# Startup work split, weight-ready handshake and Vector-engine step order in the hand-synchronised attention and FFN kernel

A Trainium2 kernel in raw Bass, reviewed for correctness before it was run.

## The reference

~~~python
import numpy as np
import jax
import jax.numpy as jnp
def _softmax(x, axis=-1):
    return jax.nn.softmax(x, axis=axis)
def _gelu(x):
    return jax.nn.gelu(x, approximate=True)
def _silu(x):
    return jax.nn.silu(x)
def _sigmoid(x):
    return jax.nn.sigmoid(x)
def _layernorm(x, axis=-1, eps=1e-05):
    m = jnp.mean(x, axis=axis, keepdims=True)
    v = jnp.var(x, axis=axis, keepdims=True)
    return (x - m) / jnp.sqrt(v + eps)
def _scatter_add(tgt, idx, src, axis=0):
    return tgt.at[idx].add(src)
def _segment_sum(src, seg, n):
    return jax.ops.segment_sum(src, seg, n)
kernel_name = 'mk_xattn_ffn_d1_seqx_r2_9a7529'
def setup_inputs(seed: int=0):
    np.random.seed(seed)
    _w = jnp.asarray
    def _rec_inputs():
        import jax
        import jax.numpy as jnp
        _rk = jax.random.key(seed)
        x = -0.0003929 + 0.9999 * jax.random.normal(jax.random.fold_in(_rk, 1), (4, 1024, 512), jnp.float32)
        _lenS = 1024 - jax.random.randint(jax.random.fold_in(_rk, 7), (4,), 0, max(1, 1024 // 4) + 1, jnp.int32)
        _lenS2 = 1024 - jax.random.randint(jax.random.fold_in(_rk, 8), (4,), 0, max(1, 1024 // 4) + 1, jnp.int32)
        _ctx_1024P = jax.random.normal(jax.random.fold_in(_rk, 11), (4, 16, 512), jnp.float32)
        _ctx_1024c = jax.random.dirichlet(jax.random.fold_in(_rk, 511), 0.3 * jnp.ones((16,), jnp.float32), (4, 1024))
        _ctx_1024t = jnp.einsum('bsk,bkd->bsd', _ctx_1024c, _ctx_1024P)
        _ctx_1024t = _ctx_1024t * jax.lax.rsqrt(jnp.mean(jnp.square(_ctx_1024t)) + 1e-12) * 0.953939
        ctx_1024 = 2.81802e-05 + 1.00001 * (_ctx_1024t + 0.3 * jax.random.normal(jax.random.fold_in(_rk, 611), (4, 1024, 512), jnp.float32))
        return (x, ctx_1024)
    x, ctx_1024 = _rec_inputs()
    def _L0_xattn_setup():
        import jax, jax.numpy as jnp
        import numpy as np
        B, L, D = (4, 2048, 512)
        key = jax.random.key(seed)
        k1, k2 = jax.random.split(key)
        Q = jax.random.normal(k1, (B, L, D), dtype=jnp.float32)
        K = jax.random.normal(k2, (B, L, D), dtype=jnp.float32)
        return {'Q': Q, 'K': K}
    _L0_xattn_all = _L0_xattn_setup()
    _L0_xattn_in = {k: v for k, v in _L0_xattn_all.items() if k in ()}
    del _L0_xattn_all
    def _L0_ffn_setup():
        import jax, jax.numpy as jnp
        import numpy as np
        IN_FEATURES = 512
        ACT_BITS = 4
        def _hadamard(size: int) -> np.ndarray:
            h = np.array([[1.0]], dtype=np.float64)
            while h.shape[0] < size:
                h = np.block([[h, h], [h, -h]])
            return (h / np.sqrt(size)).astype(np.float32)
        def _quantize_activations(x, bits=ACT_BITS):
            pos = 2 ** (bits - 1) - 1
            neg = 2 ** (bits - 1)
            scale = jnp.clip(jnp.max(jnp.abs(jax.lax.stop_gradient(x)), axis=-1, keepdims=True), 1e-05) / pos
            q = jnp.clip(jnp.round(x / scale), -neg, pos) * scale
            return x + jax.lax.stop_gradient(q - x)
        def _ternary_quantize_ste(w):
            scale = jnp.clip(jnp.mean(jnp.abs(jax.lax.stop_gradient(w)), axis=1, keepdims=True), 1e-05)
            n = w / scale
            tern = jnp.where(n > 0.5, 1.0, jnp.where(n < -0.5, -1.0, 0.0))
            q = tern * scale
            return w + jax.lax.stop_gradient(q - w)
        key = jax.random.key(seed)
        k1, k2 = jax.random.split(key)
        x = jax.random.normal(k1, (8, 4096, IN_FEATURES), dtype=jnp.float32)
        bound = 1.0 / np.sqrt(IN_FEATURES)
        weight = jax.random.uniform(k2, (512, IN_FEATURES), dtype=jnp.float32, minval=-bound, maxval=bound)
        return {'x': x, 'weight': weight}
    _L0_ffn_all = _L0_ffn_setup()
    _L0_ffn_in = {k: v for k, v in _L0_ffn_all.items() if k in ('weight',)}
    del _L0_ffn_all
    return {'x': x, 'ctx_1024': ctx_1024, 'L0_ffn_weight': _L0_ffn_in['weight']}
def reference(x, ctx_1024, L0_ffn_weight):
    import jax
    import jax.numpy as jnp
    def _L0_xattn_ref(Q, K):
        import jax, jax.numpy as jnp
        import numpy as np
        B, L, D = (4, 2048, 512)
        scores = jnp.einsum('btd,bsd->bts', K, K)
        Lq = Q.shape[1]
        mask = jnp.tril(jnp.ones((Lq, Lq), dtype=scores.dtype))
        scores = scores * mask[None, :, :]
        Q_proj = jnp.einsum('bts,bsd->btd', scores, Q)
        return Q + Q_proj
    def _L0_ffn_ref(x, weight):
        import jax, jax.numpy as jnp
        import numpy as np
        IN_FEATURES = 512
        ACT_BITS = 4
        def _hadamard(size: int) -> np.ndarray:
            h = np.array([[1.0]], dtype=np.float64)
            while h.shape[0] < size:
                h = np.block([[h, h], [h, -h]])
            return (h / np.sqrt(size)).astype(np.float32)
        def _quantize_activations(x, bits=ACT_BITS):
            pos = 2 ** (bits - 1) - 1
            neg = 2 ** (bits - 1)
            scale = jnp.clip(jnp.max(jnp.abs(jax.lax.stop_gradient(x)), axis=-1, keepdims=True), 1e-05) / pos
            q = jnp.clip(jnp.round(x / scale), -neg, pos) * scale
            return x + jax.lax.stop_gradient(q - x)
        def _ternary_quantize_ste(w):
            scale = jnp.clip(jnp.mean(jnp.abs(jax.lax.stop_gradient(w)), axis=1, keepdims=True), 1e-05)
            n = w / scale
            tern = jnp.where(n > 0.5, 1.0, jnp.where(n < -0.5, -1.0, 0.0))
            q = tern * scale
            return w + jax.lax.stop_gradient(q - w)
        H = jnp.asarray(_hadamard(IN_FEATURES))
        xh = x @ H
        xq = _quantize_activations(xh)
        wq = _ternary_quantize_ste(weight)
        return jnp.einsum('bsi,oi->bso', xq, wq)
    x = x + _L0_xattn_ref(_layernorm(x, axis=-1), ctx_1024)
    x = x + _L0_ffn_ref(_layernorm(x, axis=-1), L0_ffn_weight)
    return x
_drawn_inputs = setup_inputs
def setup_inputs(seed=0):
    import zlib
    import numpy as np
    out = dict(_drawn_inputs(seed))
    spreads = {}
    factors = {'L0_ffn_weight': 200.0}
    for name, (base, spread) in spreads.items():
        noise = np.random.default_rng([zlib.crc32(name.encode()), seed]).standard_normal(out[name].shape)
        drawn = base * np.exp(spread * noise) if base else spread * noise
        out[name] = jnp.asarray(drawn.astype(out[name].dtype))
    for name, factor in factors.items():
        out[name] = (out[name] * factor).astype(out[name].dtype)
    return out
~~~

## The kernel before

This version passed the check below.

~~~python
from contextlib import ExitStack
import concourse.bass as bass
from concourse import mybir
ALU = mybir.AluOpType
ACT = mybir.ActivationFunctionType
AX_X = mybir.AxisListType.X
F32 = mybir.dt.float32
F32R = mybir.dt.float32r
BF16 = mybir.dt.bfloat16
P = 128
B, L, D = 4, 1024, 512
NT = L // P
NC = D // P
HALF = L // 2
HT = NT // 2
EPS = 1e-5
QPOS, QNEG = 7.0, -8.0
QMIN = 1e-5
ROUND = 1.5 * 2.0**23
CONSTS = 3 * 16
ITEMS = [("s0", j) for j in range(HT)] + [("s1", j) for j in range(NT)]
NI = len(ITEMS)
SLOTS = NT + 2
FRONT_A = [[(0, 5), (0, 6)], [(0, 7)], [(0, 9)], [(0, 10)], [(0, 11)], [], [], [],
           [(1, 0)], [(1, 2), (1, 3)]]
FRONT_B = [[], [(0, 8)], [], [], [], [], [], [],
           [(1, 1)], [(1, 4)]]
EARLY = 5
UNITS = [[], [], [], [0], [1], [2, 3], [4, 5], [6, 7], [], []]
NU = 2 * NC
AHEAD = 2
SECOND_PART = 5
STATS_AHEAD = 4
def score_span(kind, j):
    low, high = (0, HALF) if kind == "s0" else (HALF, L)
    return max(low, P * j), high
def score_base(kind, j):
    return sum(score_span(kind, i)[1] - score_span(kind, i)[0] for i in range(j))
def has_diagonal(kind, j):
    return score_span(kind, j)[0] == P * j
def diagonals_before(b, k):
    return NT * b + sum(has_diagonal(*ITEMS[i]) for i in range(k))
def build(nc, x_in, ctx_in, w_in, ident_in, had_in, mask_in, out):
    with ExitStack() as stack:
        def sb(name, shape, dt=F32):
            return stack.enter_context(nc.sbuf_tensor(name, shape, dt))
        def sem(name):
            return stack.enter_context(nc.semaphore(name))
        def bank(name):
            return stack.enter_context(nc.psum_tensor(name, [P, D], F32))
        ps_item = [bank(f"ps_item{i}") for i in range(2)]
        ps_att = [bank(f"ps_att{i}") for i in range(2)]
        ps_ut = bank("ps_ut")
        ps_had = bank("ps_had")
        ps_qt = bank("ps_qt")
        ps_ffn = bank("ps_ffn")
        ident = sb("ident", [P, P])
        ident_r = sb("ident_r", [P, P], F32R)
        had = sb("had", [P, P])
        had_r = sb("had_r", [P, P], F32R)
        mask = sb("mask", [P, P])
        mean_scales = sb("mean_scales", [P, 2])
        minus_half = sb("minus_half", [P, 1])
        round_up = sb("round_up", [P, 1])
        round_down = sb("round_down", [P, 1])
        eps = sb("eps", [P, 2])
        ones = sb("ones", [P, P])
        w_raw = sb("w_raw", [P, NC, D])
        w_part = sb("w_part", [P, NC, D])
        w_thr = sb("w_thr", [P, D])
        w_below = sb("w_below", [P, NC, D], BF16)
        w_t = sb("w_t", [P, NC, D], BF16)
        w_row = sb("w_row", [P, D])
        kt_raw = sb("kt_raw", [P, NC, L])
        kt_hi = sb("kt_hi", [P, NC, L], F32R)
        kt_lo = sb("kt_lo", [P, NC, L], F32R)
        x_raw = sb("x_raw", [P, NT, D])
        q_hi = sb("q_hi", [P, NT, D], F32R)
        q_lo = sb("q_lo", [P, NT, D], F32R)
        n_half = {"s0": score_base("s0", HT), "s1": score_base("s1", NT)}
        a_hi = {h: sb(f"a_hi_{h}", [P, n], F32R) for h, n in n_half.items()}
        a_lo = {h: sb(f"a_lo_{h}", [P, n], F32R) for h, n in n_half.items()}
        q_full = sb("q_full", [P, 2, D])
        z = sb("z", [P, 4, D])
        pairs = sb("pairs", [P, 2, NC, P])
        u = sb("u", [P, 2, NC, P])
        ut_hi = sb("ut_hi", [P, D], F32R)
        ut_lo = sb("ut_lo", [P, D], F32R)
        junk = sb("junk", [P, D])
        v = sb("v", [P, D])
        qt = sb("qt", [P, NC, P], BF16)
        y = sb("y", [P, 4, D])
        bn = sb("bn", [P, NT, 6])
        mv = sb("mv", [P, NT, 2])
        var_eps = sb("var_eps", [P, NT])
        rstd = sb("rstd", [P, NT])
        z_sum = sb("z_sum", [P, NT])
        z_mean = sb("z_mean", [P, NT, 2])
        z_sq = sb("z_sq", [P, NT])
        z_sq_eps = sb("z_sq_eps", [P, NT])
        z_rstd = sb("z_rstd", [P, NT])
        h_max = sb("h_max", [P, NT])
        h_top = sb("h_top", [P, NT])
        h_inv = sb("h_inv", [P, NT])
        q_inv = sb("q_inv", [P, NT])
        q_scale = sb("q_scale", [P, NT])
        const_in = sem("const_in")
        weight_in = sem("weight_in")
        kt_in = [sem(f"kt_in{n}") for n in range(NU)]
        x_in_sem = [sem(f"x_in{j}") for j in range(NT)]
        stored = [sem(f"stored{i}") for i in range(4)]
        item_done = sem("item_done")
        att_done = sem("att_done")
        ut_done = sem("ut_done")
        had_done = sem("had_done")
        qt_done = sem("qt_done")
        ffn_done = sem("ffn_done")
        w_sum_done = sem("w_sum_done")
        kt_hi_done = sem("kt_hi_done")
        w_abs_done = sem("w_abs_done")
        item_hi = sem("item_hi")
        q_hi_done = sem("q_hi_done")
        sq_done = sem("sq_done")
        ut_hi_done = sem("ut_hi_done")
        v_done = sem("v_done")
        qt_copied = sem("qt_copied")
        ones_done = sem("ones_done")
        dve_const = sem("dve_const")
        kt_lo_done = [sem(f"kt_lo_done{half}") for half in range(2)]
        masked = sem("masked")
        item_lo = sem("item_lo")
        bn_done = sem("bn_done")
        mv_done = sem("mv_done")
        q_done = sem("q_done")
        z_done = sem("z_done")
        z_mean_done = sem("z_mean_done")
        u0_done = sem("u0_done")
        ut_lo_done = sem("ut_lo_done")
        max_done = sem("max_done")
        top_done = sem("top_done")
        inv_done = sem("inv_done")
        q_inv_done = sem("q_inv_done")
        clipped = sem("clipped")
        y_scaled = sem("y_scaled")
        w_row_done = sem("w_row_done")
        w_thr_done = sem("w_thr_done")
        w_below_done = sem("w_below_done")
        w_t_done = sem("w_t_done")
        pool_const = sem("pool_const")
        var_eps_done = sem("var_eps_done")
        rstd_done = sem("rstd_done")
        q_lo_done = sem("q_lo_done")
        pairs_done = sem("pairs_done")
        u_done = sem("u_done")
        z_eps_done = sem("z_eps_done")
        z_rstd_done = sem("z_rstd_done")
        y_done = sem("y_done")
        w_over_done = sem("w_over_done")
        kt_chunks = ctx_in.rearrange("b (c p) t -> p (b c) t", p=P)
        x_rows = x_in.rearrange("b (j p) d -> p (b j) d", p=P)
        out_rows = out.rearrange("b (j p) d -> p (b j) d", p=P)
        def f32(ap):
            return ap.bitcast(F32)
        def unit(n):
            half, c = divmod(n, NC)
            return c, slice(HALF * half, HALF * half + HALF)
        def item_parts(k):
            kind, j = ITEMS[k]
            ps = ps_item[k % 2]
            first, end = score_span(kind, j)
            at = score_base(kind, j)
            cols = slice(at, at + end - first)
            return ps[:, 0:end - first], a_hi[kind][:, cols], a_lo[kind][:, cols]
        block = stack.enter_context(nc.Block())
        @block.sync
        def _(sp):
            def load_kt(b, n):
                c, rows = unit(n)
                sp.dma_start(kt_raw[:, c:c + 1, rows], kt_chunks[:, bass.ds(NC * b + c, 1), rows]).then_inc(kt_in[n], 16)
            def load_x(b, j):
                sp.dma_start(x_raw[:, j:j + 1, :], x_rows[:, bass.ds(NT * b + j, 1), :]).then_inc(x_in_sem[j], 16)
            def batch(b, last):
                for s in range(SLOTS):
                    if not last and s < 2:
                        for n in range(NC * s, NC * s + NC):
                            sp.wait_ge(kt_lo_done[s], NC * b + n % NC + 1)
                            load_kt(b + 1, n)
                    if not last and s < NT:
                        sp.wait_ge(z_done, NT * b + s + 1)
                        load_x(b + 1, s)
                    if s >= 3:
                        i = s - 3
                        sp.wait_ge(y_done, NT * b + i + 1)
                        sp.dma_start(out_rows[:, bass.ds(NT * b + i, 1), :], y[:, i % 4:i % 4 + 1, :]).then_inc(
                            stored[i % 4], 16)
                i = NT - 1
                sp.wait_ge(y_done, NT * b + i + 1)
                sp.dma_start(out_rows[:, bass.ds(NT * b + i, 1), :], y[:, i % 4:i % 4 + 1, :]).then_inc(
                    stored[i % 4], 16)
            for n in range(NC):
                load_kt(0, n)
            sp.dma_start(ident[:], ident_in).then_inc(const_in, 16)
            sp.dma_start(had[:], had_in).then_inc(const_in, 16)
            sp.dma_start(mask[:], mask_in).then_inc(const_in, 16)
            load_x(0, 0)
            sp.dma_start(w_raw[:], w_in.rearrange("(c p) o -> p c o", p=P)).then_inc(weight_in, 16)
            for n in range(NC, NU):
                load_kt(0, n)
            for j in range(1, NT):
                load_x(0, j)
            with sp.Fori(0, B - 1) as b:
                batch(b, False)
            batch(B - 1, True)
            for i in range(4):
                sp.wait_ge(stored[i], 16 * B * NT // 4)
        @block.tensor
        def _(pe):
            def item(b, k):
                kind, j = ITEMS[k]
                ps = ps_item[k % 2]
                pe.wait_ge(kt_lo_done[0], NC * b + NC)
                if kind == "s1":
                    pe.wait_ge(kt_lo_done[1], NC * b + NC)
                if not (isinstance(b, int) and b == 0 and k < 2):
                    pe.wait_ge(item_lo, NI * b + k - 1)
                first, end = score_span(kind, j)
                n = end - first
                steps = [(c, l, r) for l, r in ((kt_hi, kt_hi), (kt_hi, kt_lo), (kt_lo, kt_hi)) for c in range(NC)]
                for n_step, (c, l, r) in enumerate(steps):
                    last = nc.tensor.matmul(ps[:, 0:n], l[:, c, P * j:P * j + P], r[:, c, first:end],
                                            start=(n_step == 0), stop=(n_step == len(steps) - 1 and first != P * j))
                if first == P * j:
                    last = nc.tensor.matmul(ps[:, 0:P], ident_r[:], ident_r[:], start=False, stop=True)
                last.then_inc(item_done, 1)
            def attention(b, i, steps):
                kind = "s0" if i < HT else "s1"
                if steps[0] == 0:
                    pe.wait_ge(item_lo, NI * b + max(ITEMS.index((kind, j)) for j in range(i + 1)) + 1)
                    pe.wait_ge(q_lo_done, NT * b + i + 1)
                    pe.wait_ge(q_hi_done, NT * b + i + 1)
                for n in range(*steps):
                    j = n // 3
                    at = score_base(kind, j) + P * i - score_span(kind, j)[0]
                    l, r = ((a_hi, q_hi), (a_hi, q_lo), (a_lo, q_hi))[n % 3]
                    last = nc.tensor.matmul(ps_att[i % 2][:], l[kind][:, at:at + P], r[:, j, :],
                                            start=(n == 0), stop=(n == 3 * i + 2))
                if n == 3 * i + 2:
                    last.then_inc(att_done, 1)
            def transpose_u(b, i):
                pe.wait_ge(u_done, NT * b + i + 1)
                pe.wait_ge(u0_done, NT * b + i + 1)
                for c in range(NC):
                    last = nc.tensor.transpose(ps_ut[:, P * c:P * c + P], u[:, i % 2, c, :], ident[:])
                last.then_inc(ut_done, 1)
            def hadamard(b, i):
                pe.wait_ge(ut_lo_done, NT * b + i + 1)
                for c in range(NC):
                    cols = slice(P * c, P * c + P)
                    nc.tensor.matmul(ps_had[:, cols], ut_hi[:, cols], had_r[:], start=True, stop=False)
                    last = nc.tensor.matmul(ps_had[:, cols], ut_lo[:, cols], had_r[:], start=False, stop=True)
                last.then_inc(had_done, 1)
            def transpose_q(b, i):
                pe.wait_ge(clipped, NT * b + i + 1)
                for c in range(NC):
                    last = nc.tensor.transpose(ps_qt[:, P * c:P * c + P], v[:, P * c:P * c + P], ident[:])
                last.then_inc(qt_done, 1)
            def ffn(b, i):
                pe.wait_ge(qt_copied, NT * b + i + 1)
                pe.wait_ge(y_scaled, NT * b + i)
                for c in range(NC):
                    last = nc.tensor.matmul(ps_ffn[:], qt[:, c, :], w_t[:, c, :], start=(c == 0), stop=(c == NC - 1))
                last.then_inc(ffn_done, 1)
            def front(b, items, last):
                for off, k in items:
                    if not (last and off):
                        item(b + off, k)
            def batch(b, last):
                for s in range(SLOTS):
                    total = 3 * (s + 1)
                    first = total if s == 0 else total - SECOND_PART if 2 <= s < NT else 0
                    if s == 0:
                        attention(b, s, (0, first))
                    front(b, FRONT_A[s], last)
                    if s and first:
                        attention(b, s, (0, first))
                    if 1 <= s <= NT:
                        transpose_u(b, s - 1)
                    if s >= 2:
                        transpose_q(b, s - 2)
                    front(b, FRONT_B[s], last)
                    if 0 < s < NT:
                        attention(b, s, (first, total))
                    if s >= 2:
                        ffn(b, s - 2)
                    if 1 <= s <= NT:
                        hadamard(b, s - 1)
            pe.wait_ge(dve_const, 2)
            item(0, 0)
            pe.wait_ge(ones_done, 1)
            for c in range(NC):
                pe.wait_ge(w_abs_done, c + 1)
                last = nc.tensor.matmul(ps_ffn[:], ones[:], w_part[:, c, :], start=(c == 0), stop=(c == NC - 1))
            last.then_inc(w_sum_done, 1)
            for k in range(1, EARLY):
                item(0, k)
            pe.wait_ge(w_row_done, 1)
            pe.wait_ge(w_t_done, NC)
            with pe.Fori(0, B - 1) as b:
                batch(b, False)
            batch(B - 1, True)
        @block.scalar
        def _(act):
            def split_kt(b, n):
                c, rows = unit(n)
                if not (isinstance(b, int) and b == 0):
                    act.wait_ge(item_done, NI * (b - 1) + (NI if n >= NC else NI - HT))
                act.wait_ge(kt_in[n], 16 * b + 16)
                nc.scalar.copy(kt_hi[:, c, rows], kt_raw[:, c, rows]).then_inc(kt_hi_done, 1)
            def item(b, k):
                ps, hi, _ = item_parts(k)
                if has_diagonal(*ITEMS[k]):
                    act.wait_ge(masked, diagonals_before(b, k) + 1)
                else:
                    act.wait_ge(item_done, NI * b + k + 1)
                nc.scalar.copy(hi, ps).then_inc(item_hi, 1)
            def values_hi(b, i):
                act.wait_ge(q_done, NT * b + i + 1)
                nc.scalar.copy(q_hi[:, i, :], q_full[:, i % 2, :]).then_inc(q_hi_done, 1)
            def square(b, i):
                act.wait_ge(z_mean_done, NT * b + i + 1)
                nc.scalar.activation(junk[:], z[:, i % 4, :], ACT.Square, bias=z_mean[:, i, 0:1],
                                     accum_out=z_sq[:, i:i + 1]).then_inc(sq_done, 1)
            def split_u(b, i):
                act.wait_ge(ut_done, NT * b + i + 1)
                nc.scalar.copy(ut_hi[:], ps_ut[:]).then_inc(ut_hi_done, 1)
            def quantise(b, i):
                act.wait_ge(q_inv_done, NT * b + i + 1)
                nc.scalar.activation(v[:], ps_had[:], ACT.Identity, bias=round_up[:],
                                     scale=q_inv[:, i:i + 1]).then_inc(v_done, 1)
            def copy_qt(b, i):
                act.wait_ge(qt_done, NT * b + i + 1)
                nc.scalar.activation(qt[:], ps_qt[:].rearrange("p (c t) -> p c t", c=NC), ACT.Identity,
                                     bias=round_down[:]).then_inc(qt_copied, 1)
            def front(b, items, last):
                for off, k in items:
                    if not (last and off):
                        item(b + off, k)
            def batch(b, last):
                for s in range(SLOTS):
                    if 1 <= s <= NT:
                        square(b, s - 1)
                    if s >= 2:
                        quantise(b, s - 2)
                    front(b, FRONT_A[s], last)
                    if 1 <= s <= NT:
                        split_u(b, s - 1)
                    if s >= 2:
                        copy_qt(b, s - 2)
                    if s + AHEAD < NT:
                        values_hi(b, s + AHEAD)
                    if s >= NT and not last:
                        values_hi(b + 1, s - NT)
                    front(b, FRONT_B[s], last)
                    if not last:
                        for n in UNITS[s]:
                            split_kt(b + 1, n)
            for n in range(NC):
                split_kt(0, n)
            act.wait_ge(weight_in, 16)
            for c in range(NC):
                nc.scalar.activation(w_part[:, c, :], w_raw[:, c, :], ACT.Abs).then_inc(w_abs_done, 1)
            values_hi(0, 0)
            for n in range(NC, NU):
                split_kt(0, n)
            item(0, 0)
            item(0, 1)
            values_hi(0, 1)
            for k in range(2, EARLY):
                item(0, k)
            act.wait_ge(pool_const, 5)
            with act.Fori(0, B - 1) as b:
                batch(b, False)
            batch(B - 1, True)
        @block.vector
        def _(dve):
            def split_kt(b, n):
                c, rows = unit(n)
                dve.wait_ge(kt_hi_done, NU * b + n + 1)
                nc.vector.tensor_tensor(kt_lo[:, c, rows], kt_raw[:, c, rows], f32(kt_hi[:, c, rows]),
                                        ALU.subtract).then_inc(kt_lo_done[n // NC], 1)
            def mask_item(b, k):
                if has_diagonal(*ITEMS[k]):
                    ps = item_parts(k)[0]
                    dve.wait_ge(item_done, NI * b + k + 1)
                    nc.vector.tensor_tensor(ps[:, 0:P], ps[:, 0:P], mask[:], ALU.mult).then_inc(masked, 1)
            def split_item(b, k):
                ps, hi, lo = item_parts(k)
                dve.wait_ge(item_hi, NI * b + k + 1)
                nc.vector.tensor_tensor(lo, ps, f32(hi), ALU.subtract).then_inc(item_lo, 1)
            def item(b, k):
                mask_item(b, k)
                split_item(b, k)
            def statistics(b, i):
                dve.wait_ge(x_in_sem[i], 16 * b + 16)
                nc.vector.bn_stats(bn[:, i, :], x_raw[:, i, :])
            def mean_variance(i):
                nc.vector.bn_aggr(mv[:, i, :], bn[:, i, :]).then_inc(mv_done, 1)
            def values(b, i):
                dve.wait_ge(rstd_done, NT * b + i + 1)
                if not (isinstance(b, int) and b == 0 and i < 2):
                    dve.wait_ge(q_lo_done, NT * b + i - 1)
                nc.vector.tensor_scalar(q_full[:, i % 2, :], x_raw[:, i, :], mv[:, i, 0:1], rstd[:, i:i + 1],
                                        ALU.subtract, ALU.mult).then_inc(q_done, 1)
            def residual(b, i):
                dve.wait_ge(att_done, NT * b + i + 1)
                nc.vector.scalar_tensor_tensor(out=z[:, i % 4, :], in0=ps_att[i % 2][:], scalar=1.0, in1=x_raw[:, i, :],
                                               op0=ALU.mult, op1=ALU.add,
                                               accum_out=z_sum[:, i:i + 1]).then_inc(z_done, 1)
                dve.wait_ge(z_done, NT * b + i + 1)
                nc.vector.tensor_scalar(z_mean[:, i, :], mean_scales[:], z_sum[:, i:i + 1], None,
                                        ALU.mult).then_inc(z_mean_done, 1)
            def first_chunk(b, i):
                dve.wait_ge(pairs_done, 2 * (NT * b + i) + 1)
                dve.wait_ge(z_mean_done, NT * b + i + 1)
                nc.vector.scalar_tensor_tensor(out=u[:, i % 2, 0, :], in0=pairs[:, i % 2, 0, :],
                                               scalar=z_mean[:, i, 1:2], in1=pairs[:, i % 2, 1, :],
                                               op0=ALU.subtract, op1=ALU.add).then_inc(u0_done, 1)
            def split_u(b, i):
                dve.wait_ge(ut_hi_done, NT * b + i + 1)
                nc.vector.tensor_tensor(ut_lo[:], ps_ut[:], f32(ut_hi[:]), ALU.subtract).then_inc(ut_lo_done, 1)
            def row_scale(b, i):
                at = slice(i, i + 1)
                dve.wait_ge(had_done, NT * b + i + 1)
                nc.vector.tensor_reduce(h_max[:, at], ps_had[:], AX_X, ALU.max,
                                        apply_absolute_value=True).then_inc(max_done, 1)
                dve.wait_ge(max_done, NT * b + i + 1)
                dve.wait_ge(z_rstd_done, NT * b + i + 1)
                nc.vector.tensor_scalar(h_top[:, at], h_max[:, at], z_rstd[:, at], QMIN, ALU.mult,
                                        ALU.max).then_inc(top_done, 1)
                dve.wait_ge(top_done, NT * b + i + 1)
                nc.vector.reciprocal(h_inv[:, at], h_top[:, at]).then_inc(inv_done, 1)
                nc.vector.tensor_scalar(q_scale[:, at], h_top[:, at], 1.0 / QPOS, None, ALU.mult)
                dve.wait_ge(inv_done, NT * b + i + 1)
                nc.vector.tensor_scalar(q_inv[:, at], h_inv[:, at], z_rstd[:, at], QPOS, ALU.mult,
                                        ALU.mult).then_inc(q_inv_done, 1)
            def clip(b, i):
                dve.wait_ge(v_done, NT * b + i + 1)
                nc.vector.tensor_scalar(v[:], v[:], ROUND + QNEG, ROUND + QPOS, ALU.max, ALU.min).then_inc(clipped, 1)
            def scale_ffn(b, i):
                dve.wait_ge(ffn_done, NT * b + i + 1)
                dve.wait_ge(stored[i % 4], 16 * (2 * b + i // 4))
                nc.vector.scalar_tensor_tensor(out=y[:, i % 4, :], in0=ps_ffn[:], scalar=q_scale[:, i:i + 1],
                                               in1=w_row[:], op0=ALU.mult, op1=ALU.mult).then_inc(y_scaled, 1)
            def front(b, items, last):
                for off, k in items:
                    if not (last and off):
                        item(b + off, k)
            def batch(b, last):
                for s in range(SLOTS):
                    i = s + STATS_AHEAD
                    if s == 0:
                        residual(b, s)
                    if s >= 2:
                        row_scale(b, s - 2)
                    if s >= 3:
                        scale_ffn(b, s - 3)
                    if 1 <= s <= NT:
                        first_chunk(b, s - 1)
                    if 0 < s and i < NT:
                        statistics(b, i)
                    elif 0 < s <= NT and not last:
                        statistics(b + 1, i - NT)
                    if 2 <= s < SLOTS - 1:
                        clip(b, s - 2)
                    if s < SLOTS - 1:
                        front(b, FRONT_A[s], last)
                    else:
                        (_, k0), (_, k1) = FRONT_A[s]
                        if not last:
                            mask_item(b + 1, k0)
                        clip(b, s - 2)
                        if not last:
                            split_item(b + 1, k0)
                            item(b + 1, k1)
                    if 1 <= s <= NT:
                        split_u(b, s - 1)
                    if s + AHEAD < NT:
                        values(b, s + AHEAD)
                    if s >= NT and not last:
                        values(b + 1, s - NT)
                    front(b, FRONT_B[s], last)
                    if not last:
                        for n in UNITS[s]:
                            split_kt(b + 1, n)
                    if 0 < s < NT:
                        residual(b, s)
                    if (0 < s and i < NT) or (NT <= i <= NT + STATS_AHEAD and not last):
                        mean_variance(i % NT)
                scale_ffn(b, NT - 1)
            nc.vector.memset(mean_scales[:, 0:1], -1.0 / D)
            nc.vector.memset(mean_scales[:, 1:2], NC / D)
            nc.vector.memset(ones[:], 1.0).then_inc(ones_done, 1)
            for n in range(NC):
                split_kt(0, n)
            dve.wait_ge(const_in, CONSTS)
            nc.vector.tensor_copy(ident_r[:], ident[:]).then_inc(dve_const, 1)
            nc.vector.tensor_copy(had_r[:], had[:]).then_inc(dve_const, 1)
            def first_statistics(i):
                dve.wait_ge(x_in_sem[i], 16)
                nc.vector.bn_stats(bn[:, i, :], x_raw[:, i, :]).then_inc(bn_done, 1)
                dve.wait_ge(bn_done, i + 1)
                mean_variance(i)
            first_statistics(0)
            values(0, 0)
            item(0, 0)
            first_statistics(1)
            dve.wait_ge(w_sum_done, 1)
            nc.vector.tensor_scalar(w_row[:], ps_ffn[:], 1.0 / D, QMIN, ALU.mult, ALU.max).then_inc(w_row_done, 1)
            dve.wait_ge(w_row_done, 1)
            nc.vector.tensor_scalar(w_thr[:], w_row[:], 0.5, None, ALU.mult).then_inc(w_thr_done, 1)
            values(0, 1)
            item(0, 1)
            def below(c):
                nc.vector.scalar_tensor_tensor(out=w_below[:, c, :], in0=w_raw[:, c, :], scalar=-1.0, in1=w_thr[:],
                                               op0=ALU.mult, op1=ALU.is_gt).then_inc(w_below_done, 1)
            def ternary(c):
                dve.wait_ge(w_below_done, c + 1)
                dve.wait_ge(w_over_done, c + 1)
                nc.vector.scalar_tensor_tensor(out=w_t[:, c, :], in0=w_part[:, c, :], scalar=0.0, in1=w_below[:, c, :],
                                               op0=ALU.is_gt, op1=ALU.subtract).then_inc(w_t_done, 1)
            dve.wait_ge(w_thr_done, 1)
            below(0)
            below(1)
            item(0, 2)
            below(2)
            below(3)
            item(0, 3)
            ternary(0)
            first_statistics(2)
            ternary(1)
            first_statistics(3)
            ternary(2)
            item(0, 4)
            ternary(3)
            first_statistics(4)
            with dve.Fori(0, B - 1) as b:
                batch(b, False)
            batch(B - 1, True)
        @block.gpsimd
        def _(pool):
            def norm(b, i):
                at = slice(i, i + 1)
                pool.wait_ge(mv_done, NT * b + i + 1)
                nc.gpsimd.tensor_tensor(var_eps[:, at], mv[:, i, 1:2], eps[:, 0:1], ALU.add).then_inc(var_eps_done, 1)
                pool.wait_ge(var_eps_done, NT * b + i + 1)
                nc.gpsimd.tensor_tensor(rstd[:, at], var_eps[:, at], minus_half[:], ALU.pow).then_inc(rstd_done, 1)
            def values_lo(b, i):
                pool.wait_ge(q_hi_done, NT * b + i + 1)
                nc.gpsimd.tensor_tensor(q_lo[:, i, :], q_full[:, i % 2, :], f32(q_hi[:, i, :]),
                                        ALU.subtract).then_inc(q_lo_done, 1)
            def butterflies(b, i):
                r = i % 2
                pool.wait_ge(z_done, NT * b + i + 1)
                lower, upper = z[:, i % 4, 0:2 * P], z[:, i % 4, 2 * P:4 * P]
                p = pairs[:, r, :, :].rearrange("p c t -> p (c t)")
                nc.gpsimd.tensor_tensor(p[:, 0:2 * P], lower, upper, ALU.add).then_inc(pairs_done, 1)
                nc.gpsimd.tensor_tensor(p[:, 2 * P:4 * P], lower, upper, ALU.subtract).then_inc(pairs_done, 1)
                pool.wait_ge(pairs_done, 2 * (NT * b + i) + 2)
                nc.gpsimd.tensor_tensor(u[:, r, 2, :], pairs[:, r, 2, :], pairs[:, r, 3, :], ALU.add)
                both = pairs[:, r, :, :].rearrange("p (g h) t -> p g h t", h=2)
                to = u[:, r, :, :].rearrange("p (g h) t -> p g h t", h=2)
                nc.gpsimd.tensor_tensor(to[:, :, 1, :], both[:, :, 0, :], both[:, :, 1, :], ALU.subtract).then_inc(u_done, 1)
            def norm_z(b, i):
                at = slice(i, i + 1)
                pool.wait_ge(sq_done, NT * b + i + 1)
                nc.gpsimd.tensor_tensor(z_sq_eps[:, at], z_sq[:, at], eps[:, 1:2], ALU.add).then_inc(z_eps_done, 1)
                pool.wait_ge(z_eps_done, NT * b + i + 1)
                nc.gpsimd.tensor_tensor(z_rstd[:, at], z_sq_eps[:, at], minus_half[:], ALU.pow).then_inc(z_rstd_done, 1)
            def add_z(b, i):
                pool.wait_ge(y_scaled, NT * b + i + 1)
                nc.gpsimd.tensor_tensor(y[:, i % 4, :], y[:, i % 4, :], z[:, i % 4, :], ALU.add).then_inc(y_done, 1)
            def batch(b, last):
                for s in range(SLOTS):
                    if 1 <= s <= NT:
                        butterflies(b, s - 1)
                        norm_z(b, s - 1)
                    if s + AHEAD < NT:
                        norm(b, s + AHEAD)
                    if s >= NT and not last:
                        norm(b + 1, s - NT)
                    if s + 1 < NT:
                        values_lo(b, s + 1)
                    if s == SLOTS - 1 and not last:
                        values_lo(b + 1, 0)
                    if s >= 3:
                        add_z(b, s - 3)
                add_z(b, NT - 1)
            nc.gpsimd.memset(minus_half[:], -0.5).then_inc(pool_const, 1)
            nc.gpsimd.memset(round_up[:], ROUND).then_inc(pool_const, 1)
            nc.gpsimd.memset(round_down[:], -ROUND).then_inc(pool_const, 1)
            nc.gpsimd.memset(eps[:, 0:1], EPS).then_inc(pool_const, 1)
            nc.gpsimd.memset(eps[:, 1:2], D * EPS).then_inc(pool_const, 1)
            pool.wait_ge(pool_const, 5)
            norm(0, 0)
            values_lo(0, 0)
            for n in range(NC, NU):
                c, rows = unit(n)
                pool.wait_ge(kt_hi_done, n + 1)
                nc.gpsimd.tensor_tensor(kt_lo[:, c, rows], kt_raw[:, c, rows], f32(kt_hi[:, c, rows]),
                                        ALU.subtract).then_inc(kt_lo_done[1], 1)
            norm(0, 1)
            pool.wait_ge(w_thr_done, 1)
            for c in range(NC):
                nc.gpsimd.tensor_tensor(w_part[:, c, :], w_raw[:, c, :], w_thr[:], ALU.subtract).then_inc(w_over_done, 1)
            with pool.Fori(0, B - 1) as b:
                batch(b, False)
            batch(B - 1, True)
def kernel(x, ctx_1024, L0_ffn_weight):
    import numpy as np
    import concourse.bacc as bacc
    from concourse import mybir as mb
    from concourse.bass_utils import run_bass_kernel_spmd
    had = np.ones((1, 1), np.float32)
    while had.shape[0] < P:
        had = np.block([[had, had], [had, -had]])
    arrays = {
        "x_dram": np.ascontiguousarray(x),
        "ctx_dram": np.ascontiguousarray(np.transpose(ctx_1024, (0, 2, 1))),
        "weight_dram": np.ascontiguousarray(np.transpose(L0_ffn_weight)),
        "ident_dram": np.eye(P, dtype=np.float32),
        "had_dram": np.ascontiguousarray(had, dtype=np.float32),
        "mask_dram": np.triu(np.ones((P, P), np.float32)),
    }
    nc = bacc.Bacc("TRN2", target_bir_lowering=False, num_devices=1)
    args = [nc.dram_tensor(n, a.shape, mb.dt.from_np(a.dtype), kind="ExternalInput").ap() for n, a in arrays.items()]
    out = nc.dram_tensor("out_dram", (B, L, D), mb.dt.float32, kind="ExternalOutput").ap()
    build(nc, *args, out)
    r = run_bass_kernel_spmd(nc, [arrays], core_ids=[0])
    return r.results[0]["out_dram"]
~~~

## The change

The change shortens the startup and takes work off the critical path of each step. The Vector engine takes over two of the four second-half context splits of batch 0 that GpSimd did, and its prologue interleaves score items with the ternary weight work in a new order. TensorE no longer stalls before its main loop on the ternary weights, because a later wait already covers them. Within a step, the residual now runs before the next value normalisation and the context splits, so that GpSimd and ScalarE get `z` sooner.

~~~diff
--- before.py
+++ after.py
@@ -144,9 +144,8 @@
         y_scaled = sem("y_scaled")
         w_row_done = sem("w_row_done")
         w_thr_done = sem("w_thr_done")
         w_below_done = sem("w_below_done")
-        w_t_done = sem("w_t_done")
         pool_const = sem("pool_const")
         var_eps_done = sem("var_eps_done")
         rstd_done = sem("rstd_done")
         q_lo_done = sem("q_lo_done")
@@ -181,10 +180,10 @@
                 sp.dma_start(x_raw[:, j:j + 1, :], x_rows[:, bass.ds(NT * b + j, 1), :]).then_inc(x_in_sem[j], 16)
             def batch(b, last):
                 for s in range(SLOTS):
                     if not last and s < 2:
+                        sp.wait_ge(kt_lo_done[s], NC * b + NC)
                         for n in range(NC * s, NC * s + NC):
-                            sp.wait_ge(kt_lo_done[s], NC * b + n % NC + 1)
                             load_kt(b + 1, n)
                     if not last and s < NT:
                         sp.wait_ge(z_done, NT * b + s + 1)
                         load_x(b + 1, s)
@@ -302,10 +301,8 @@
                 last = nc.tensor.matmul(ps_ffn[:], ones[:], w_part[:, c, :], start=(c == 0), stop=(c == NC - 1))
             last.then_inc(w_sum_done, 1)
             for k in range(1, EARLY):
                 item(0, k)
-            pe.wait_ge(w_row_done, 1)
-            pe.wait_ge(w_t_done, NC)
             with pe.Fori(0, B - 1) as b:
                 batch(b, False)
             batch(B - 1, True)
         @block.scalar
@@ -483,18 +480,20 @@
                             split_item(b + 1, k0)
                             item(b + 1, k1)
                     if 1 <= s <= NT:
                         split_u(b, s - 1)
+                    if 2 <= s < NT:
+                        residual(b, s)
                     if s + AHEAD < NT:
                         values(b, s + AHEAD)
                     if s >= NT and not last:
                         values(b + 1, s - NT)
                     front(b, FRONT_B[s], last)
+                    if s == 1:
+                        residual(b, s)
                     if not last:
                         for n in UNITS[s]:
                             split_kt(b + 1, n)
-                    if 0 < s < NT:
-                        residual(b, s)
                     if (0 < s and i < NT) or (NT <= i <= NT + STATS_AHEAD and not last):
                         mean_variance(i % NT)
                 scale_ffn(b, NT - 1)
             nc.vector.memset(mean_scales[:, 0:1], -1.0 / D)
@@ -511,38 +510,40 @@
                 dve.wait_ge(bn_done, i + 1)
                 mean_variance(i)
             first_statistics(0)
             values(0, 0)
+            for n in range(NC, NC + 2):
+                split_kt(0, n)
             item(0, 0)
             first_statistics(1)
             dve.wait_ge(w_sum_done, 1)
             nc.vector.tensor_scalar(w_row[:], ps_ffn[:], 1.0 / D, QMIN, ALU.mult, ALU.max).then_inc(w_row_done, 1)
             dve.wait_ge(w_row_done, 1)
             nc.vector.tensor_scalar(w_thr[:], w_row[:], 0.5, None, ALU.mult).then_inc(w_thr_done, 1)
+            item(0, 1)
             values(0, 1)
-            item(0, 1)
             def below(c):
                 nc.vector.scalar_tensor_tensor(out=w_below[:, c, :], in0=w_raw[:, c, :], scalar=-1.0, in1=w_thr[:],
                                                op0=ALU.mult, op1=ALU.is_gt).then_inc(w_below_done, 1)
             def ternary(c):
                 dve.wait_ge(w_below_done, c + 1)
                 dve.wait_ge(w_over_done, c + 1)
                 nc.vector.scalar_tensor_tensor(out=w_t[:, c, :], in0=w_part[:, c, :], scalar=0.0, in1=w_below[:, c, :],
-                                               op0=ALU.is_gt, op1=ALU.subtract).then_inc(w_t_done, 1)
+                                               op0=ALU.is_gt, op1=ALU.subtract)
             dve.wait_ge(w_thr_done, 1)
             below(0)
+            item(0, 2)
             below(1)
-            item(0, 2)
+            item(0, 3)
             below(2)
             below(3)
-            item(0, 3)
             ternary(0)
+            item(0, 4)
+            ternary(1)
             first_statistics(2)
-            ternary(1)
+            ternary(2)
+            ternary(3)
             first_statistics(3)
-            ternary(2)
-            item(0, 4)
-            ternary(3)
             first_statistics(4)
             with dve.Fori(0, B - 1) as b:
                 batch(b, False)
             batch(B - 1, True)
@@ -602,9 +603,9 @@
             nc.gpsimd.memset(eps[:, 1:2], D * EPS).then_inc(pool_const, 1)
             pool.wait_ge(pool_const, 5)
             norm(0, 0)
             values_lo(0, 0)
-            for n in range(NC, NU):
+            for n in range(NC + 2, NU):
                 c, rows = unit(n)
                 pool.wait_ge(kt_hi_done, n + 1)
                 nc.gpsimd.tensor_tensor(kt_lo[:, c, rows], kt_raw[:, c, rows], f32(kt_hi[:, c, rows]),
                                         ALU.subtract).then_inc(kt_lo_done[1], 1)
~~~

## The check

The check is the build for the chip, then a run in the instruction-level simulator with its race detector on. The run must end, and the outputs must be finite and agree with the reference within bounds. The ways it can end:

A. it passes
B. a data race: two accesses to the same memory (SBUF, PSUM or DRAM) that nothing orders, a PSUM bank conflict among them
C. a semaphore race: a wait that different increments can meet, or an increment or clear that is not ordered with a wait and can change what the wait sees
D. deadlock or hang: instructions wait on each other for ever, whether the build finds the cycle, the simulator stops, or the run times out
E. NaN or inf turns up in an output or on the way
F. wrong values: finite, but they differ from the reference by more than the check allows
G. a read of memory that was never written or still holds another tile's data, or an access out of bounds
H. the build refuses the kernel: no space, an operand or instruction that the hardware rules do not allow, or a check of the builder such as low-precision accumulation
I. the chip stops the program with an error

## The review, before the run

**`w_t` without its semaphore.** DVE writes it in `ternary(c)`; PE first reads it in `ffn(0, 0)` at step 2. Earlier in that step, `transpose_q(0, 0)` executes `pe.wait_ge(clipped, NT * b + i + 1)`. `clip(0, 0)` is a DVE instruction issued after all four `ternary` calls, so its increment implies they finished. The old kernel already relied on a later instruction's increment in this way: `u[:, r, 2, :]` on GpSimd has none of its own, and `bn_stats` in the loop is covered by the `z_done` wait.

**`ps_ffn` without PE's `w_row_done` wait.** DVE reads the weight sums there. PE overwrites the bank only in `ffn(0, 0)`, behind the same `clipped` wait. Safe.

**PE entering the loop early.** `attention(0, 0)` still waits for `item_lo` 1, `q_lo_done` 1 and `q_hi_done` 1. Items 5 and 6 reuse `ps_item` banks behind `item_lo` >= 4 and 5, which cover items 3 and 4. `ident` and `had_r` are covered by `dve_const`.

**`kt_lo_done[1]`.** This deserves the least trust, because DVE (units 4, 5) and GpSimd (units 6, 7) now increment it unordered with each other in batch 0.
- A wait for 1, 2 or 3 would be ambiguous. The remaining waits are PE's `NC * b + NC` and SP's new `sp.wait_ge(kt_lo_done[s], NC * b + NC)`, so for b=0 the value 4 needs all four increments.
- A batch-1 increment cannot fill in. It needs a `kt_raw` reload that SP issues after its own wait for 4, and ScalarE's split of units 4–7 waits for `item_done` 12, after PE's last batch-0 wait.
- The same chain orders batch 1's `kt_hi` and `kt_lo` writes after GpSimd's and DVE's batch-0 accesses.
- GpSimd's range now starts at `NC + 2`, so no unit is done twice or skipped.

**Prologue deadlock.**
- DVE `split_kt(0, 4)` waits for `kt_hi_done` 5. ScalarE gets there after `values_hi(0, 0)`, which needs `q_done` 1; DVE has already issued `values(0, 0)`.
- `item(0, 1)` now precedes `values(0, 1)`, which matches ScalarE's order of `item(0, 1)` then `values_hi(0, 1)`.
- `values(0, 1)` needs GpSimd's `norm(0, 1)`, which needs `mv_done` 2, incremented earlier by DVE.
- Items 2, 3 and 4 need `item_lo` 1, 2 and 3 on PE, all issued in order.
- `ternary(0)` needs `w_over_done`, which depends only on `w_thr_done` and earlier work. No cycle.
- The wait on `w_thr_done` still stands before `below(0)`, and the `w_below_done` counts stay in order.

**Residual moved up, deadlock.** At step s it waits for `att_done`. PE first runs FRONT_A, `transpose_u(s-1)`, `transpose_q(s-2)`, FRONT_B and the attention tail. DVE's contributions (FRONT_A items, `first_chunk`, `clip`) are all issued earlier. FRONT_B is empty for steps 2–7. At step 1 it holds item 8, and there the residual stays after `front(b, FRONT_B[s], last)`. Attention s needs the values made at step s-2, so delaying `values(b, s + AHEAD)` closes no loop.

**Residual moved up, hazards.**
- `z[:, i % 4, :]`: `add_z(s-4)` precedes `butterflies(s-1)` on GpSimd, and `first_chunk(s-1)` waits for `pairs_done` before the residual.
- `ps_att`: PE writes attention s after `transpose_u(s-2)`, which needs `z_done` of residual s-2.
- `bn_stats` to `bn_aggr`: `statistics` still precedes the residual's `z_done` wait. Step 8 has no residual and is unchanged: `item(1, 1)` follows PE's wait on a later `clipped`.
- `q_full`: `values` still waits for `q_lo_done`.
- `x_raw[s]`: its reload waits for `z_done`, and `values(b, s)` ran two steps earlier.

**Coverage and numerics.** The residual runs at step 0, step 1 and steps 2–7, once each. The arithmetic is unchanged; the moved `kt_lo` units use the same fp32 subtraction. No shape or dtype changes, and no operand form is new.

Chances: A 88%, B 4%, C 4%, D 2%, E 0.3%, F 0.7%, G 0.4%, H 0.5%, I 0.1%.
Forecast: A

## The result

The version passed the check.

## Which parts matter

Each of these was run through the same check:

- the change without its part at lines 148 to 148 (from `w_t_done = sem("w_t_done")`) of the kernel before: passed the check

## Why

The run settles that the kernel passes. The explanation comes from reading; the one part-run kept the declaration `w_t_done = sem("w_t_done")` with the rest of the change, so it shows only that an unused semaphore does no harm.

**Dropped waits on `w_t` and `w_row`.** PE first reads `w_t` and rewrites `ps_ffn` in `ffn(0, 0)`, at step 2 of batch 0. At step 1, `transpose_u(0, 0)` waits for `u0_done` 1. At step 2, `transpose_q(0, 0)` runs `pe.wait_ge(clipped, NT * b + i + 1)`. DVE issues both producers after all four `ternary` calls and after the read of `ps_ffn` into `w_row`. Through ScalarE's item 9 and `qt_copied`, `ffn(0, 0)` also stands behind DVE's mask of item 9 in step 2. Moving a `ternary` call behind that mask would expose `w_t` (not run).

**Two engines on `kt_lo_done[1]`.** In batch 0 DVE gives two increments (units 4, 5) and GpSimd two (units 6, 7), unordered with each other.
- Every remaining wait asks for the full count: `pe.wait_ge(kt_lo_done[1], NC * b + NC)` and SP's `sp.wait_ge(kt_lo_done[s], NC * b + NC)`. For batch 0 that is 4.
- Batch 1 cannot contribute early. Its splits need reloads that SP issues after its wait for 4, and ScalarE waits for `item_done` 12 on those units.
- Leaving GpSimd's range at `range(NC, NU)` would give six increments. Units 4 and 5 would be written twice, and 4 would no longer mean all four units (not run).

**Prologue order.** On DVE, `values(0, 0)` stands before `split_kt(0, 4)`. On ScalarE, `values_hi(0, 0)`, which waits for `q_done` 1, stands before unit 4's copy. With DVE's two swapped, DVE would wait for `kt_hi_done` 5 with `values(0, 0)` behind it, while ScalarE waited for `q_done` 1 with that copy behind it (not run).

Likewise DVE's `values(0, 1)` still stands before `item(0, 2)`. ScalarE needs `q_done` 2 in `values_hi(0, 1)` before it reaches its own item 2. With those swapped, each would wait for the other (not run).

**The residual moved up.**
- Deadlock: attention s uses values that DVE issued at step s-2, because `AHEAD` is 2. Putting `residual(b, s)` before `values(b, s + AHEAD)` closes no loop.
- `z`: from step 4 on, the slot's last reader, `add_z(s-4)`, runs on GpSimd at step s-1; for steps 2 and 3 it is an `add_z` of the batch before. `first_chunk(s-1)` waits for `pairs_done` of step s and stands before the residual.
- `ps_att`: PE rewrites a bank only after `transpose_u(s-2)`, which depends on the residual that read it.
- `bn`: the loop's `bn_stats` has no increment. At steps 1 to 7 `statistics` still precedes the residual's `dve.wait_ge(z_done, NT * b + i + 1)`, and `mean_variance` still follows it. Moving the residual above `statistics` would remove that wait from between the pair (not run).

**Not settled.** It is not known whether SP's old per-unit waits on `kt_lo_done[1]` would have been refused. By count they already stood behind all four batch-0 increments: SP waits for `z_done` 1 first, that needs `att_done` 1, and PE passes `item(0, 4)`'s wait for 4 before it enters the loop. No speed was shown.

## On a chip

The pass leaves open whether, on silicon, a later DVE increment vouches for earlier DVE writes that carry none, as `clipped` now does for `w_t`. The Trainium skill's VectorE page says the pipeline drain is not a data-visibility fence; its measured stale reads, by the Vector engine itself, went away with one intervening DVE operation. Here the reader is another engine, and many DVE operations stand between. No chip run is shown.

## The review in hindsight

The forecast was right. The deciding steps were finding the later wait that covers each dropped one ("`clip(0, 0)` is a DVE instruction issued after all four `ternary` calls") and counting that a wait for 4 on `kt_lo_done[1]` needs all four increments from the two engines.

Two points were looser than the code allows. The review says "A wait for 1, 2 or 3 would be ambiguous" without placing SP's old waits: these already stood behind `z_done` 1, and so behind PE's wait for 4.

It also lists, under deadlock, that at step 1 the residual "stays after `front(b, FRONT_B[s], last)`", as if that place were needed. PE's item 8 waits for `item_lo` 7 and attention 1 for `item_lo` 2, both supplied before DVE's part of item 8. By count, the earlier place would not have deadlocked either (not run). Neither point affects the forecast.

## What to carry to other kernels

When a wait on an engine's compute instructions is deleted, find a remaining wait that the consumer meets before its first read or overwrite; it covers the deleted one if the increment it needs is carried by a compute instruction that the producer issues after its last access. When a second engine starts to increment a semaphore, unordered with the first, a wait is safe if it asks for the sum of both engines' increments or already stands behind all of those increments, and if no later round can add to it early. When work is moved within one engine's stream, compare the order with each partner engine's stream, and check which unsignalled pairs relied on a wait inside the moved block.
